# Gated delta-rule attention over eight heads, then a routed-expert feed-forward

A Trainium2 kernel in raw Bass, and a series of changes to it. Each change is traced through the code, then its result is given.

The kernel runs eight attention heads through a software pipeline: in each of eleven steps, as far as these heads exist, head A is projected and normalised, head B has its 128 by 128 triangular matrices inverted, head C is scanned over four chunks, and head E is scaled and added to the output. PE does the products in eight PSUM banks, ACT and DVE move and gate the results, Pool solves the 32 by 32 diagonal blocks, and SP moves data by DMA. Per-head buffers such as `TT`, `qE` and `vtok` exist twice and are reused every second head. Five instruction streams are written by hand, and only counting semaphores order them; some counts get one extra at the start from `raise_once`. A feed-forward part with routed experts follows after the last head.

## The inputs

The reference program's inputs, by name, type and shape:

~~~text
x: float32 [4, 256, 256]
ctx_512: float32 [4, 256, 64]
L0_attn_Wq: float32 [256, 1024]
L0_attn_Wk: float32 [256, 2048]
L0_attn_Wv: float32 [256, 2048]
L0_attn_Wb: float32 [256, 16]
L0_attn_Wa: float32 [256, 8]
L0_attn_A_log: float32 [8]
L0_attn_dt_bias: float32 [8]
L0_attn_conv_q_w: float32 [1024, 1, 4]
L0_attn_conv_k_w: float32 [2048, 1, 4]
L0_attn_conv_v_w: float32 [2048, 1, 4]
L0_attn_Wg: float32 [256, 1024]
L0_attn_norm_w: float32 [128]
L0_attn_Wo: float32 [1024, 256]
L0_xattn_Wq: float32 [64, 64]
L0_xattn_Wk: float32 [64, 64]
L0_xattn_gamma_raw: float32 []
L0_ffn_gate_w: float32 [8, 256]
L0_ffn_base_gate_up: float32 [256, 1408]
L0_ffn_base_down: float32 [704, 256]
L0_ffn_expert_gate_up: float32 [8, 256, 1408]
L0_ffn_expert_down: float32 [8, 704, 256]
~~~

## The kernel

This version passes the check below. Parts that the changes do not touch are left out, as marked.

~~~python
from contextlib import ExitStack
import numpy as np
import concourse.bass as bass
from concourse import mybir
F32 = mybir.dt.float32
ALU = mybir.AluOpType
ACT = mybir.ActivationFunctionType
P = 128
BATCH, SEQ, HID = 4, 256, 256
T = BATCH * SEQ
KT_H = HID // P
TT_N = T // P
HEADS, DH = 8, 128
STEPS = 64
CH = SEQ // STEPS
MU = 2 * STEPS
BC = BATCH * CH
NB = 32
BLOCKS = MU // NB
HALF = NB // 2
CONV = 4
EPS = 1e-5
CTX = 64
TOPK = int(SEQ * 0.3)
ROUNDS = -(-TOPK // 8)
LN_EXP = "natural_log_exp_and_others"
K_PROJ = 10
EXPERTS = 8
JOBS = 2 * T // P + EXPERTS - 1
SLOT_TILES = JOBS + JOBS % 2
# ... lines 31 to 52 left out
MASKS = mask_table()
MASK_AT = {}
# ... lines 55 to 58 left out
MASK_W = _at
def some(v):
    return not isinstance(v, int) or v > 0
class Head:
    def __init__(self, h, par, use):
        self.h, self.par, self.use = h, par, use
def run_heads(step):
    head = lambda h: Head(h, h % 2, h // 2) if 0 <= h < HEADS else None
    for s in range(HEADS + 3):
        step(head(s), head(s - 1), head(s - 2), head(s - 3))
# ... lines 69 to 77 left out
LEVEL_KINDS = ("p32", "t32", "x32", "p64", "t64")
ITEMS = b_items()
B_ITEMS = len(ITEMS)
AT = {item: i for i, item in enumerate(ITEMS)}
QK_END = AT["qk", BATCH - 1] + 1
V_END = AT["vtok", BATCH - 1] + 1
PRE = 3 * BATCH
PER_HEAD = {k: sum(1 for kind, _ in ITEMS if kind == k) for k in dict(ITEMS)}
LEVEL_SLOT = {8: ("p32",), 9: ("t32",), 10: ("x32",), 11: ("p64",)}
def attention(nc, ctx, t, dram):
    sb, sem = t["sb"], t["sem"]
    masks = sb("masks", [P, MASK_W])
    def mask(name, rows=P):
        at, n = MASK_AT[name]
        return masks[0:rows, at:at + n]
# ... lines 93 to 108 left out
    normw = sb("normw", [P, 1])
    wbuf = [sb(f"wbuf{i}", [P, KT_H, 5, DH]) for i in range(2)]
    wo = [sb(f"wo{i}", [P, HID]) for i in range(2)]
    wg = [sb(f"wg{i}", [P, KT_H, DH]) for i in range(2)]
    cwh = [sb(f"cwh{i}", [P, 5, CONV]) for i in range(2)]
    sh = [sb(f"sh{i}", [P, 4, BC]) for i in range(2)]
    kT = [sb(f"kT{i}", [P, BATCH, CH, MU]) for i in range(2)]
    qE = [sb(f"qE{i}", [P, BATCH, CH, STEPS]) for i in range(2)]
    vtok = [sb(f"vtok{i}", [P, BATCH, CH, DH]) for i in range(2)]
    mq = [sb(f"mq{i}", [P, BATCH, CH, STEPS]) for i in range(2)]
    gate = [sb(f"gate{i}", [P, T]) for i in range(2)]
    y = [sb(f"y{i}", [P, 2, SEQ]) for i in range(2)]
    kraw = sb("kraw", [P, 2 * T])
    qraw = sb("qraw", [P, T])
    vraw = sb("vraw", [P, 2 * T])
    ksum = sb("ksum", [P, BC])
    kn = sb("kn", [P, BC])
    beta_n = sb("beta_n", [P, BC])
    minus_beta = sb("minus_beta", [P, BC])
    qn = sb("qn", [P, HEADS, TT_N])
    factor = sb("factor", [P, TT_N])
    kend = sb("kend", [P, BATCH, CH, DH])
    osq = sb("osq", [P, T])
    sq = [osq[:, i * 512:(i + 1) * 512] for i in range(2)]
    gm = sb("gm", [STEPS, BC, STEPS])
    dx = sb("dx", [P, BC, STEPS])
    ex = sb("ex", [P, BC, STEPS])
    dm = sb("dm", [P, BC, STEPS])
    aT = sb("aT", [P, BATCH, CH, MU])
    TT = [sb(f"TT{i}", [P, BATCH, CH, MU]) for i in range(2)]
    X1 = sb("X1", [P, BC, STEPS])
    P32 = sb("P32", [P, BC, NB])
    XP = sb("XP", [P, BC, STEPS])
    blk = sb("blk", [P, NB, NB])
    inv = sb("inv", [P, HALF, NB])
    term = sb("term", [P, 136])
    a_blocks = nc.dram_tensor("a_blocks", (BC * BLOCKS * NB * NB,), F32, kind="Internal").ap()
    inverses = nc.dram_tensor("inverses", (BC * BLOCKS * NB * NB,), F32, kind="Internal").ap()
    R = sb("R", [P, BATCH, DH])
    U = R
    S = sb("S", [P, BATCH, DH])
    oT = sb("oT", [P, BATCH, SEQ])
    og = oT[:, :, :].rearrange("p b t -> p (b t)")
    bankA, bankB, bankC = t["banks"][0:2], t["banks"][2:6], t["banks"][6:8]
    zs = vraw[0:STEPS, 0:BC * 24].rearrange("p (n c) -> p n c", c=24)
    zt = vraw[0:STEPS, 512:512 + 768].rearrange("p (i n) -> p i n", i=3)
    flat = [w[:, :, :, :].rearrange("p b c n -> p (b c n)") for w in (aT, TT[0], TT[1])]
    hT, kcT = flat[0][0:CTX, 0:T], flat[0][0:CTX, T:2 * T]
    qcT, ctok = flat[1][0:CTX, 0:T], flat[1][:, T:T + 512]
# ... lines 158 to 197 left out
    proj_done = sem("proj_done")
    gate_mm = sem("gate_mm")
    evac_done = sem("evac_done")
    conv_step = sem("conv_step")
    silu_done = sem("silu_done")
    gate_done = sem("gate_done")
    gm_done = sem("gm_done")
    dmat_done = sem("dmat_done")
    dexp_done = sem("dexp_done")
    dm_done = sem("dm_done")
    sq_done = sem("sq_done")
    norm_mm = sem("norm_mm")
    sums_done = sem("sums_done")
    beta_step = sem("beta_step")
    kn_done = sem("kn_done")
    osums_done = sem("osums_done")
    factor_done = sem("factor_done")
    qe_done = sem("qe_done")
    b_mm = sem("b_mm")
    at_done = sem("at_done")
    qk_used = sem("qk_used")
    kend_done = sem("kend_done")
    vtok_done = sem("vtok_done")
    p32_done = sem("p32_done")
    t32_done = sem("t32_done")
    x32_done = sem("x32_done")
    p64_done = sem("p64_done")
    tt_done = sem("tt_done")
    tt_zero = sem("tt_zero")
    zeros_done = sem("zeros_done")
    a_out = sem("a_out")
# ... lines 229 to 235 left out
    r_done = sem("r_done")
    u_mm = sem("u_mm")
    u_done = sem("u_done")
    o_mm = sem("o_mm")
# ... lines 240 to 251 left out
    wo_in = [wo_in0, wo_in1]
    raised = {"pe": [o_mm, oss_mm, u_mm, wo_mm], "dve": [acc_done, og_step], "act": [osq_done]}
    def raise_once(eng, who):
        for n in raised[who]:
            eng.sem_inc(n, 1)
    left = {"gram": at_done, "qk": qk_used, "kend": kend_done, "vtok": vtok_done, "p32": p32_done, "t32": t32_done, "x32": x32_done, "p64": p64_done, "t64": tt_done}
    def a_free(pe, kind, i, h):
        if kind == "decay":
            if i < 2:
                if some(h):
                    pe.wait_ge(sums_done, 6 * h - 1 + i)
            else:
                pe.wait_ge(dexp_done, 4 * h + i - 1)
        elif kind == "proj":
            if i < 2:
                pe.wait_ge(dexp_done, 4 * h + 3 + i)
            elif i < 7:
                pe.wait_ge(conv_step, 30 * h + 3 * i - 3)
            else:
                pe.wait_ge(conv_step, 30 * h + 3 * i)
        elif kind == "norm":
            if i == 0:
                pe.wait_ge(conv_step, 30 * h + 18)
            elif i < 4:
                pe.wait_ge(sums_done, 6 * h + i)
            elif some(h):
                pe.wait_ge(gate_done, 2 * h - 5 + i)
            elif i == 4:
                pe.wait_ge(conv_step, 30 * h + 30)
            else:
                pe.wait_ge(sums_done, 6 * h + 4)
        elif isinstance(h, int) and h == HEADS - 1:
            pe.wait_ge(sums_done, 6 * HEADS - 1 + i)
        elif i == 0:
            pe.wait_ge(conv_step, 30 * (h + 1) + 30)
        else:
            pe.wait_ge(sums_done, 6 * (h + 1) + 4)
    proj_bank = lambda p: p % 2 if p < 6 else 0
    norm_bank = lambda i: 1 if i < 4 else i % 2
    def b_free(pe, idx, h):
        if idx >= 4:
            kind, k = ITEMS[idx - 4]
            pe.wait_ge(left[kind], PER_HEAD[kind] * h + k + 1)
        elif not isinstance(h, int) or h > 0:
            kind, k = ITEMS[idx - 4 + B_ITEMS]
            pe.wait_ge(left[kind], PER_HEAD[kind] * (h - 1) + k + 1)
    def sync_program(sp):
# ... lines 299 to 312 left out
        for i in range(4):
            if some(8 + i):
                sp.wait_ge(ctx_used, 8 + i)
            sp.dma_start(dram["sim"][2 * i:2 * i + 2].rearrange("n p m -> p n m"),
                         simout[:, i * 512:(i + 1) * 512].rearrange("p (n m) -> p n m", n=2)).then_inc(sim_out, 16)
        sp.wait_ge(sim_out, 64)
        diag = a_blocks.rearrange("(n q r i) -> q r n i", n=BC, q=BLOCKS, r=NB)
        blocks = a_blocks.rearrange("(p x) -> p x", x=NB * NB)
        solved = inverses.rearrange("(p r k i) -> k p r i", k=2, r=HALF, i=NB)
        back = inverses.rearrange("(n q r i) -> q r n i", n=BC, q=BLOCKS, r=NB)
        def gather(B):
            sp.wait_ge(at_done, 4 * B.h + 4)
            for q in range(BLOCKS):
                rows_ = slice(q * NB, (q + 1) * NB)
                sp.dma_start(diag[q], aT[rows_, :, :, rows_].rearrange("p b c n -> p (b c) n")).then_inc(a_out, 16)
            sp.wait_ge(a_out, 16 * BLOCKS * (B.h + 1))
            for k in range(2):
                sp.dma_start(blk[k * STEPS:(k + 1) * STEPS, :, :].rearrange("p r i -> p (r i)"), blocks).then_inc(blk_in, 16)
        def scatter(B):
            sp.wait_ge(inv_done, B.h + 1)
            for k in range(2):
                sp.dma_start(solved[k], inv[k * STEPS:(k + 1) * STEPS, :, :]).then_inc(inv_out, 16)
            sp.wait_ge(inv_out, 32 * (B.h + 1))
            if B.h < 2:
                sp.wait_ge(tt_zero, B.h + 1)
            else:
                sp.wait_ge(u_mm, 4 * (B.h - 1) + 1)
            for q in range(BLOCKS):
                rows_ = slice(q * NB, (q + 1) * NB)
                sp.dma_start(TT[B.par][rows_, :, :, rows_].rearrange("p b c n -> p (b c) n"), back[q]).then_inc(tt_in, 16)
        def step(A, B, C, E):
            if B:
                gather(B)
            if A:
                if A.h >= 2:
                    sp.wait_ge(topk_step, 2 * ROUNDS * (A.h - 1))
                sp.dma_start(simw[A.par][:, :], dram["sim"][A.h]).then_inc(sim_in[A.par], 16)
                if A.h >= 2:
                    sp.wait_ge(proj_done, K_PROJ * (A.h - 1))
                for i, (w, j) in enumerate((("Wq", 0), ("Wk", 0), ("Wk", 1), ("Wv", 0), ("Wv", 1))):
                    src = dram[w].rearrange("(k p) (j h n) -> p k j h n", p=P, n=DH, h=HEADS)[:, :, j, A.h, :]
                    sp.dma_start(wbuf[A.par][:, :, i, :], src).then_inc(w_in[A.par], 16)
            if B:
                scatter(B)
                if B.h >= 2:
                    sp.wait_ge(wo_mm, 4 * (B.h - 1) + 1)
                sp.dma_start(wg[B.par][:, :, :], dram["Wg"].rearrange("(k p) (h n) -> h p k n", p=P, n=DH)[B.h]).then_inc(wo_in[B.par], 16)
                sp.dma_start(wo[B.par][:, :], dram["Wo"].rearrange("(h p) n -> h p n", p=P)[B.h]).then_inc(wo_in[B.par], 16)
            if B and B.h == 0:
                sp.wait_ge(zero_done, 1)
                for m in range(SLOT_TILES):
                    sp.dma_start(dram["slots_x"][m], zero).then_inc(slots_zeroed, 16)
        run_heads(step)
    PROJ = [1, 2, 0, 3, 4]
# ... lines 367 to 390 left out
    def context_copies(act):
        dst = [hT[:, 0:512], hT[:, 512:T], wqkT, qcT[:, 0:512], qcT[:, 512:T], kcT[:, 0:512], kcT[:, 512:T]] \
            + [simout[:, i * 512:(i + 1) * 512] for i in range(4)]
        for i, d in enumerate(dst):
            act.wait_ge(ctx_mm, i + 1)
            rows_, cols = d.shape[0], d.shape[1]
            nc.scalar.activation(d, bankC[i % 2][0:rows_, 0:cols], ACT.Copy).then_inc(ctx_used, 1)
    def tensor_program(pe):
        mm = nc.tensor.matmul
# ... lines 400 to 425 left out
        def proj(A, p):
# ... lines 427 to 430 left out
            for kt in range(KT_H):
                last = mm(bankA[proj_bank(p)][:, :], wbuf[A.par][:, kt, wblk, :], xnT[:, kt, (p % 2) * 512:(p % 2 + 1) * 512],
                          start=kt == 0, stop=kt == 1)
            last.then_inc(proj_done, 1)
        def gates(B):
            pe.wait_ge(wo_in[B.par], 32 * (B.use + 1))
            for i in range(2):
                a_free(pe, "gate", i, B.h)
                for kt in range(KT_H):
                    last = mm(bankA[i][:, :], wg[B.par][:, kt, :], xnT[:, kt, i * 512:(i + 1) * 512], start=kt == 0, stop=kt == 1)
                last.then_inc(gate_mm, 1)
        def decays(A, these):
            pe.wait_ge(gm_done, A.h + 1)
            for i in these:
                a_free(pe, "decay", i, A.h)
                mm(bankA[i % 2][:, :], mask("rest" if i < 2 else "ones", STEPS),
                   gm[:, (i % 2) * 8:(i % 2 + 1) * 8, :].rearrange("p n t -> p (n t)"),
                   start=True, stop=True).then_inc(dmat_done, 1)
        def norm(A, i):
            pe.wait_ge(sq_done, 6 * A.h + i + 1)
            a_free(pe, "norm", i, A.h)
            for c in range(4):
                last = mm(bankA[norm_bank(i)][:, c:c + 1], sq[i % 2][:, c * P:(c + 1) * P], ones[:, 0:1], start=True, stop=True)
            last.then_inc(norm_mm, 1)
        def b_item(idx, B):
            kind, n = ITEMS[idx]
            h, par, bank = B.h, B.par, bankB[(B_ITEMS * B.h + idx) % 4]
            b_free(pe, idx, h)
            if kind in ("gram", "qk", "vtok", "kend"):
                b = n
                if kind != "kend" and b == 0:
                    pe.wait_ge(silu_done, 10 * h + 10)
                if kind == "kend" and b == 0:
                    pe.wait_ge(kt_copied, 4 * h + 4)
                for c in range(CH):
                    out = bank[:, c * P:(c + 1) * P]
                    kc = kraw[:, (b * CH + c) * MU:(b * CH + c + 1) * MU]
                    if kind == "gram":
                        last = mm(out, kc, kc, start=True, stop=True)
                    elif kind == "qk":
                        at = (b * CH + c) * STEPS
                        last = mm(bank[:, c * STEPS:(c + 1) * STEPS], kc, qraw[:, at:at + STEPS], start=True, stop=True)
                    elif kind == "kend":
                        last = nc.tensor.transpose(out, kT[par][:, b, c, :], ident)
                    else:
                        at = (b * CH + c) * MU
                        last = nc.tensor.transpose(out, vraw[:, at:at + MU], ident)
                last.then_inc(b_mm, 1)
                return
            if kind == "p32":
                pe.wait_ge(at_done, 4 * h + 2 * n + 2)
                pe.wait_ge(x1_done, 2 * h + 2)
            elif kind == "t32":
                pe.wait_ge(p32_done, 2 * h + n + 1)
            elif kind == "x32":
                pe.wait_ge(t32_done, 2 * h + n + 1)
            elif kind == "p64":
                pe.wait_ge(x32_done, 2 * h + n + 1)
            else:
                pe.wait_ge(p64_done, 2 * h + n + 1)
            for k in range(BC // 2):
                m = n * (BC // 2) + k
                a_m, t_m = aT[:, m // CH, m % CH, :], TT[par][:, m // CH, m % CH, :]
                cols = slice(k * STEPS, (k + 1) * STEPS)
                if kind == "p32":
                    last = mm(bank[:, cols], a_m, X1[:, m, :], start=True, stop=True)
                elif kind == "t32":
                    last = mm(bank[0:32, cols], P32[:, m, :], t_m.rearrange("p (g s c) -> p g s c", s=2, c=32)[:, :, 1, :], start=True, stop=True)
                elif kind == "x32":
                    last = nc.tensor.transpose(bank[0:64, cols], t_m[0:64, 0:64], ident[0:64, 0:64])
                elif kind == "p64":
                    last = mm(bank[64:128, cols], a_m[0:64, 64:128], XP[0:64, m, :], start=True, stop=True)
                else:
                    last = mm(bank[0:64, cols], XP[64:128, m, :], t_m[64:128, 64:128], start=True, stop=True)
            last.then_inc(b_mm, 1)
        def scan(C, slot):
# ... lines 507 to 514 left out
            if ph == 1:
# ... lines 516 to 523 left out
                for b in range(BATCH):
                    if c > 0:
                        pe.wait_ge(r_done, 12 * h + 4 * (c - 1) + b + 1)
                    last = mm(bankC[1][:, b * P:(b + 1) * P], TT[par][:, b, c, :], R[:, b, :] if c else vtok[par][:, b, c, :],
                              start=True, stop=True)
                last.then_inc(u_mm, 1)
            if ph == 2:
                pe.wait_ge(u_done, 4 * h + c + 1)
                if c == 0:
                    pe.wait_ge(qe_done, 2 * h + 2)
                for b in range(BATCH):
                    out = bankC[1][:, b * STEPS:(b + 1) * STEPS]
                    if c > 0:
                        mm(out, S[:, b, :], qE[par][:, b, c, :], start=True, stop=False)
                    last = mm(out, U[:, b, :], mq[par][:, b, c, :], start=c == 0, stop=True)
                last.then_inc(o_mm, 1)
                if c < CH - 1:
                    for b in range(BATCH):
                        last = mm(bankC[0][:, b * P:(b + 1) * P], kend[:, b, c, :], U[:, b, :], start=True, stop=True)
                    last.then_inc(s_mm, 1)
        def out_sums(C):
            pe.wait_ge(o_done, 4 * C.h + 4)
            pe.wait_ge(osq_done, C.h + 2)
            for n in range(TT_N):
                last = mm(bankC[0][:, n:n + 1], osq[:, n * P:(n + 1) * P], ones[:, 0:1], start=True, stop=True)
            last.then_inc(oss_mm, 1)
        def out_proj(C):
            pe.wait_ge(og_step, C.h + 2)
            pe.wait_ge(osums_done, C.h + 1)
            for n in range(4):
                if n >= 2:
                    if some(4 * C.h + n - 1):
                        pe.wait_ge(acc_done, 4 * C.h + n)
                for k in range(2):
                    tile = 2 * n + k
                    last = mm(bankC[n % 2][:, k * HID:(k + 1) * HID], og[:, tile * P:(tile + 1) * P], wo[C.par][:, :],
                              start=True, stop=True)
                last.then_inc(wo_mm, 1)
        def step(A, B, C, E):
            if B:
                for idx in range(PRE):
                    b_item(idx, B)
            if E:
                out_sums(E)
            if A:
                decays(A, (0, 1))
            if E:
                out_proj(E)
            for slot in range(12):
                if B:
                    for kind in LEVEL_SLOT.get(slot, ()):
                        for u in range(PER_HEAD[kind]):
                            b_item(AT[kind, u], B)
                if A and slot == 0:
                    decays(A, (2, 3))
                if C:
                    scan(C, slot)
                if A and slot < 10:
                    proj(A, slot)
                if B and slot == 10:
                    gates(B)
                if A and slot >= 6:
                    norm(A, slot - 6)
            if B:
                for idx in range(AT["kend", 0], B_ITEMS):
                    b_item(idx, B)
        run_heads(step)
    def scalar_program(act):
# ... lines 592 to 606 left out
        n1, n2 = BC * HEADS, BC * HEADS * 2
        a(zs[:, :, :], bankA[0][0:STEPS, 0:BC * 24].rearrange("p (n c) -> p n c", c=24), ACT.Copy).then_inc(sp_step, 1)
        act.wait_ge(sp_step, 3)
        a(zt[:, 1, 0:n1], zt[:, 1, 0:n1], ACT.Exp).then_inc(sp_step, 1)
# ... lines 611 to 645 left out
        def gates(B):
            if isinstance(B.h, int) and B.h == 0:
                act.wait_ge(slots_zeroed, 16 * SLOT_TILES)
            for i in range(2):
                if some(2 * B.h + 1 + i):
                    act.wait_ge(gate_mm, 2 * B.h + 1 + i)
                if not isinstance(B.h, int) or B.h >= 2:
                    act.wait_ge(og_step, B.h)
                a(gate[B.par][:, i * 512:(i + 1) * 512], bankA[i][:, :], ACT.Silu).then_inc(gate_done, 1)
        def decays(A, these):
            nc.scalar.preload_act_table_set(LN_EXP)
            for i in these:
# ... lines 658 to 664 left out
                dst = (dx if i < 2 else ex)[:, (i % 2) * 8:(i % 2 + 1) * 8, :]
                a(dst.rearrange("p n t -> p (n t)"), bankA[i % 2][:, :], ACT.Exp).then_inc(dexp_done, 1)
        def square(A, i):
            if i >= 2:
# ... lines 669 to 672 left out
            src = kraw[:, i * 512:(i + 1) * 512] if i < 4 else qraw[:, (i - 4) * 512:(i - 3) * 512]
            a(sq[i % 2], src, ACT.Square).then_inc(sq_done, 1)
        def out_square(C, head):
            act.wait_ge(o_done, 4 * C.h + 4)
            act.wait_ge(oss_mm, C.h + 1)
            act.wait_ge(norm_mm, 6 * head + 6)
            a(osq[:, :], oT[:, :, :].rearrange("p b t -> p (b t)"), ACT.Square).then_inc(osq_done, 1)
        def keep_k(B):
            for b in range(BATCH):
# ... lines 682 to 687 left out
        def copy_b(idx, B):
# ... lines 689 to 693 left out
            if kind == "vtok":
                b = n
                if b == 0:
                    act.wait_ge(kn_done, B.h + 1)
                    if B.h >= 2:
                        act.wait_ge(u_mm, 4 * (B.h - 1) + 1)
                for c in range(CH):
                    last = a(vtok[B.par][:, b, c, :], bank[:, c * P:(c + 1) * P], ACT.Copy, scale=kn[:, b * CH + c:b * CH + c + 1])
# ... lines 702 to 729 left out
        def step(A, B, C, E):
            if B:
                for idx in range(PRE):
                    copy_b(idx, B)
            if A:
                decays(A, (0, 1))
            if B:
                keep_k(B)
            for slot in range(12):
                if B:
                    for kind in LEVEL_SLOT.get(slot, ()):
                        for u in range(PER_HEAD[kind]):
                            copy_b(AT[kind, u], B)
                if A and slot == 0:
                    decays(A, (2, 3))
                if C:
                    scan(C, slot)
                if A and slot < 10:
                    evac(A, slot)
                if A and 1 <= slot <= 10:
                    silu(A, slot - 1)
                if B and slot == 10:
                    gates(B)
                if A and 5 <= slot <= 10:
                    square(A, slot - 5)
            if B:
                for u in range(2):
                    copy_b(AT["t64", u], B)
            if C:
                out_square(C, A.h if A else HEADS - 1)
        run_heads(step)
    def vector_program(dve):
# ... lines 762 to 793 left out
        def conv(A, p):
            dve.wait_ge(evac_done, 10 * A.h + p + 1)
            cb = PROJ[p // 2]
            src = bankA[proj_bank(p)][:, :].rearrange("p (b t) -> p b t", b=2)
            for k in range(1, CONV):
                if k > 1:
# ... lines 800 to 808 left out
                                       in1=y[p % 2][:, :, k:], op0=ALU.mult, op1=ALU.add).then_inc(conv_step, 1)
        def topk(A, k):
            w = simw[A.par][:, :]
            if k == 2 * ROUNDS - 1:
                at = (TOPK - 1) % 8
                ins = v.tensor_copy(thr[:, A.h:A.h + 1], m8[:, at:at + 1])
            elif k % 2 == 0:
                ins = v.max(out=m8[:, :], in_=w)
            else:
                ins = v.match_replace(out=w, in_to_replace=m8[:, :], in_values=w, imm_value=-3.0e38)
            ins.then_inc(topk_step, 1)
        def norm_sum(A, i):
            dve.wait_ge(norm_mm, 6 * A.h + i + 1)
            bank = bankA[norm_bank(i)][:, 0:4]
            if i < 4:
                if i == 0 and some(A.h):
                    dve.wait_ge(kn_done, A.h)
                v.tensor_scalar(ksum[:, 4 * i:4 * i + 4], bank, 1e-24, None, ALU.max).then_inc(sums_done, 1)
            else:
                v.tensor_scalar(qn[:, :, (i - 4) * 4:(i - 3) * 4][:, A.h, :], bank, 1e-24, DH * EPS, ALU.max, ALU.mult).then_inc(sums_done, 1)
        def fold_beta(A):
            if some(A.h):
                dve.wait_ge(dm_done, 2 * A.h)
                dve.wait_ge(sh_done, A.h)
            dve.wait_ge(sums_done, 6 * A.h + 4)
            v.reciprocal(beta_n[:, :], ksum[:, :]).then_inc(beta_step, 1)
            dve.wait_ge(beta_step, 3 * A.h + 1)
            v.scalar_tensor_tensor(out=minus_beta[:, :], in0=beta_n[:, :], scalar=-1.0, in1=scal[:, :, 3, :][:, A.h, :], op0=ALU.mult,
                                   op1=ALU.mult).then_inc(beta_step, 1)
            dve.wait_ge(beta_step, 3 * A.h + 2)
            v.tensor_tensor(beta_n[:, :], beta_n[:, :], scal[:, :, 3, :][:, A.h, :], ALU.mult).then_inc(beta_step, 1)
        def evac_b(idx, B):
            kind, n = ITEMS[idx]
            b = n
            if kind not in ("gram", "qk", "kend"):
                return
            dve.wait_ge(b_mm, B_ITEMS * B.h + idx + 1)
            bank = bankB[(B_ITEMS * B.h + idx) % 4][:, :]
            if kind == "gram":
                if b == 0:
                    dve.wait_ge(dm_done, 2 * B.h + 2)
                v.tensor_tensor(aT[:, b, :, :].rearrange("p c (t j) -> p (c t) j", j=2), bank.rearrange("p (t j) -> p t j", j=2),
                                dx[:, b * CH:(b + 1) * CH, :].rearrange("p c (n a) -> p (c n) a", a=1).to_broadcast([P, CH * STEPS, 2]),
                                ALU.mult).then_inc(at_done, 1)
# ... lines 853 to 864 left out
        def turn_blocks(B):
# ... lines 866 to 871 left out
            for g in range(2):
                rows_ = slice(2 * g * NB, (2 * g + 1) * NB)
                v.transpose(X1[rows_, :, g * NB:(g + 1) * NB], tt[rows_, :, rows_]).then_inc(x1_done, 1)
        def scan(C, slot):
            c, ph = slot // 3, slot % 3
# ... lines 877 to 884 left out
            if ph == 1:
                dve.wait_ge(u_mm, 4 * h + c + 2)
                if c == 0:
                    if some(4 * h):
                        dve.wait_ge(o_mm, 4 * h + 1)
                v.tensor_tensor(U[:, :, :], bankC[1][:, :].rearrange("p (b n) -> p b n", b=BATCH),
                                sh[par][:, 3, :].rearrange("p (b c a) -> p b c a", b=BATCH, a=1)[:, :, c, :].to_broadcast([P, BATCH, DH]),
                                ALU.mult).then_inc(u_done, 1)
            if ph == 2 and c < CH - 1:
                dve.wait_ge(s_mm, 3 * h + c + 1)
                for b in range(BATCH):
                    if c == 0:
                        v.tensor_copy(S[:, b, :], bankC[0][:, b * P:(b + 1) * P]).then_inc(s_done, 1)
                    else:
                        v.scalar_tensor_tensor(out=S[:, b, :], in0=S[:, b, :], scalar=sh[par][:, 2, b * CH + c:b * CH + c + 1],
                                               in1=bankC[0][:, b * P:(b + 1) * P], op0=ALU.mult, op1=ALU.add).then_inc(s_done, 1)
        def out_gate(C):
            dve.wait_ge(osq_done, C.h + 2)
            v.scalar_tensor_tensor(out=og[:, :], in0=oT[:, :, :].rearrange("p b t -> p (b t)"), scalar=normw[:, 0:1],
                                   in1=gate[C.par][:, :], op0=ALU.mult, op1=ALU.mult).then_inc(og_step, 1)
        def out_rms(E):
            dve.wait_ge(oss_mm, E.h + 2)
            v.scalar_tensor_tensor(out=factor[:, :], in0=bankC[0][:, 0:TT_N], scalar=1.0 / DH, in1=qn[:, E.h, :],
                                   op0=ALU.mult, op1=ALU.add).then_inc(osums_done, 1)
        def out_add(E):
            dve.wait_ge(factor_done, E.h + 1)
            for n in range(4):
                dve.wait_ge(wo_mm, 4 * E.h + n + 2)
                for k in range(2):
                    tile = 2 * n + k
                    last = v.scalar_tensor_tensor(out=acc[:, tile, :], in0=bankC[n % 2][:, k * HID:(k + 1) * HID],
                                                  scalar=factor[:, tile:tile + 1], in1=acc[:, tile, :], op0=ALU.mult, op1=ALU.add)
                last.then_inc(acc_done, 1)
        def step(A, B, C, E):
            if B:
                for idx in range(PRE):
                    evac_b(idx, B)
            if E:
                out_rms(E)
                out_add(E)
            for slot in range(12):
                if B:
                    if slot == 7:
                        turn_blocks(B)
                if C:
                    scan(C, slot)
                if A and slot < 10:
                    conv(A, slot)
                if A and slot >= 6:
                    norm_sum(A, slot - 6)
                if A and slot == 9:
                    fold_beta(A)
            if B:
                for b in range(BATCH):
                    evac_b(AT["kend", b], B)
            if C:
                out_gate(C)
        run_heads(step)
    def gpsimd_program(pool):
# ... lines 944 to 949 left out
        pool.wait_ge(scal_done, 4)
        g.tensor_scalar(scal[:, :, 0, :], scal[:, :, 0, :], -1.0, None, ALU.mult).then_inc(scal_done, 1)
        pool.wait_ge(scal_done, 5)
        def start(A):
            h = A.h
            if not isinstance(h, int) or h >= 2:
                if some(30 * (h - 1)):
                    pool.wait_ge(conv_step, 30 * (h - 1))
            g.tensor_copy(cwh[A.par][:, :, :].rearrange("p a k -> p (a k)"),
                          cw[:, :, :, :].rearrange("p h a k -> p h (a k)")[:, h, :]).then_inc(cwh_done, 1)
            if some(4 * h):
                pool.wait_ge(dmat_done, 4 * h)
            g.tensor_tensor(gm[:, :, :], g_sb[:, h, :].rearrange("p (n a) -> p n a", a=1).to_broadcast([STEPS, BC, STEPS]),
                            mask("upto", STEPS).rearrange("p (a n) -> p a n", a=1).to_broadcast([STEPS, BC, STEPS]),
                            ALU.mult).then_inc(gm_done, 1)
        def norm(A):
            pool.wait_ge(sums_done, 6 * A.h + 4)
            if some(4 * A.h):
                pool.wait_ge(vtok_done, 4 * A.h)
            g.tensor_tensor(kn[:, :], ksum[:, :], half.to_broadcast([P, BC]), ALU.pow).then_inc(kn_done, 1)
        def out_rms(E):
            pool.wait_ge(osums_done, E.h + 1)
            g.tensor_tensor(factor[:, :], factor[:, :], minus_half.to_broadcast([P, TT_N]), ALU.pow).then_inc(factor_done, 1)
        def decays(A):
            h = A.h
# ... lines 975 to 979 left out
        def fold_beta(A):
            h = A.h
            pool.wait_ge(dm_done, 2 * h + 1)
            pool.wait_ge(beta_step, 3 * h + 3)
            g.tensor_tensor(dx[:, :, :], dx[:, :, :], minus_beta[:, :].rearrange("p (n a) -> p n a", a=1).to_broadcast([P, BC, STEPS]),
                            ALU.mult).then_inc(dm_done, 1)
        def scalars(A):
            h = A.h
            if not isinstance(h, int) or h >= 2:
                pool.wait_ge(r_done, 12 * (h - 1))
                pool.wait_ge(u_done, 4 * (h - 1))
# ... lines 991 to 994 left out
        def q_decay(A):
            for i in range(2):
                pool.wait_ge(silu_done, 10 * A.h + 5 + i)
                if i == 0:
                    pool.wait_ge(dexp_done, 4 * A.h + 4)
                    if not isinstance(A.h, int) or A.h >= 2:
                        if some(4 * (A.h - 1)):
                            pool.wait_ge(o_mm, 4 * (A.h - 1) + 1)
                g.tensor_tensor(qE[A.par][:, 2 * i:2 * i + 2, :, :].rearrange("p b c t -> p (b c t)"), qraw[:, i * 512:(i + 1) * 512],
                                ex[:, i * 8:(i + 1) * 8, :].rearrange("p n t -> p (n t)"), ALU.mult).then_inc(qe_done, 1)
        def clear(B):
            if B.h == 0:
                pool.wait_ge(ctx_used, 11)
            else:
                pool.wait_ge(sim_out, 64)
            g.memset(TT[B.par][:, :, :, :].rearrange("p b c n -> p (b c n)"), 0.0).then_inc(tt_zero, 1)
        def invert(B):
            n = 3 + 2 * (NB - 1) - 1
            if B.h:
                pool.wait_ge(inv_out, 32 * B.h)
            g.memset(inv[:, :, :], 0.0).then_inc(inv_step, 1)
            pool.wait_ge(inv_step, n * B.h + 1)
            for k in range(2):
                half_ = inv[k * STEPS:(k + 1) * STEPS, :, :]
                g.affine_select(out=half_, in_=half_, pattern=[[-2, HALF], [1, NB]], compare_op=ALU.not_equal, fill=1.0, base=-k,
                                channel_multiplier=0).then_inc(inv_step, 1)
            pool.wait_ge(blk_in, 32 * (B.h + 1))
            for j in range(NB - 1):
                r, k = j // 2 + 1, NB - 1 - j
                step_term = term[:, 0:r * k].rearrange("p (r i) -> p r i", i=k)
                pool.wait_ge(inv_step, n * B.h + 2 * j + 3)
                g.tensor_tensor(step_term, inv[:, 0:r, j:j + 1].to_broadcast([P, r, k]), blk[:, j:j + 1, j + 1:].to_broadcast([P, r, k]),
                                ALU.mult).then_inc(inv_step, 1)
                pool.wait_ge(inv_step, n * B.h + 2 * j + 4)
                g.tensor_tensor(inv[:, 0:r, j + 1:], inv[:, 0:r, j + 1:], step_term, ALU.add).then_inc(inv_done if j == NB - 2 else inv_step, 1)
        def step(A, B, C, E):
            if B and B.h < 2:
                clear(B)
            if A:
                start(A)
            if E:
                out_rms(E)
            if B:
                invert(B)
            if A:
                decays(A)
                norm(A)
                fold_beta(A)
                scalars(A)
                q_decay(A)
        run_heads(step)
    return {"sync": sync_program, "pe": tensor_program, "act": scalar_program, "dve": vector_program, "pool": gpsimd_program}
FF = 704
FFH = FF // 2
FT = -(-FF // P)
FT_ROWS = [min(P, FF - k * P) for k in range(FT)]
WAYS = EXPERTS + 1
BACK_EARLY = 8
BASE_FIRST = 6
def feed_forward(nc, t, dram):
# ... lines 1055 to 1146 left out
    def free(eng):
        eng.wait_ge(t["acc_done"], 4 * HEADS + 1)
# ... lines 1149 to 1154 left out
        def fetch(m, par, use):
            if not isinstance(m, int) or m >= 2:
                sp.wait_ge(f_at_mm, 2 * (m + BASE_FIRST) - 6)
            sp.dma_start(xg[par][:, :], dram["slots_x"][m]).then_inc(xg_in[par], 16)
# ... lines 1159 to 1179 left out
        def store(m, par):
            sp.wait_ge(f_y, m + 1)
            sp.dma_start(dram["slots_y"][m], yb[par][:, :]).then_inc(y_out[par], 16)
# ... lines 1183 to 1198 left out
    def tensor_program(pe):
# ... lines 1200 to 1232 left out
        def ranks():
            pe.wait_ge(f_picked, 1)
            m = picked[:, 0, :, :].rearrange("p n e -> p (n e)")
            mm(dn[1][:, 64:128], later, m, start=True, stop=True)
            mm(dn[1][:, 128:192], ones_m, m, start=True, stop=True).then_inc(f_rank_mm, 1)
        def gate_up(job, xt, e, part):
            for c in (2 * part, 2 * part + 1):
# ... lines 1240 to 1245 left out
        def base(job, n):
            pe.wait_ge(f_w_landed, 1)
            return lambda part: gate_up(job, x2T[:, :, n * P:(n + 1) * P], 0, part)
        def routed(m, par):
            e = pe.value_load(expi[0:1, m:m + 1] if isinstance(m, int) else expi[0:1, bass.ds(m, 1)], min_val=0, max_val=EXPERTS - 1)
            pe.wait_ge(f_w_landed, e + 2)
            pe.wait_ge(f_xgt, 2 * m + 2)
            return (lambda part: gate_up(m + BASE_FIRST, xgT[par], e + 1, part)), e + 1
        def turn_job(job, par, e, products, turn=None):
            if products:
                products(0)
# ... lines 1257 to 1306 left out
    def scalar_program(act):
# ... lines 1308 to 1314 left out
        def inv_std(i):
            if some(TT_N * (i + 1)):
                act.wait_ge(f_mv, TT_N * (i + 1))
            a(lnv[:, :], mv[:, i, :, 1], ACT.Ln, bias=eps).then_inc(f_rstd, 1)
            act.wait_ge(f_rstd, 2 * i + 1)
            a(rstd[:, i, :], lnv[:, :], ACT.Exp, scale=-0.5).then_inc(f_rstd, 1)
# ... lines 1321 to 1329 left out
        def silu(job, half):
            act.wait_ge(f_gu_mm, 4 * job + 2 * half + 1)
            if some(job):
                act.wait_ge(f_act, 2 * job - 1 + half)
            a(sg[:, half, :], gu[2 * half][:, 0:FFH], ACT.Silu).then_inc(f_silu, 1)
        def copy_t(job, par, turn=None):
            if not isinstance(job, int) or job >= 2:
                act.wait_ge(f_dn_mm, job - 1)
            for half in range(2):
# ... lines 1339 to 1343 left out
                else:
                    a(aT[:, par, 3:5, :].rearrange("p k c -> p (k c)"), tr[1][:, 0:2 * P], ACT.Copy)
                    a(aT[0:FT_ROWS[-1], par, 5, :], tr[1][0:FT_ROWS[-1], 2 * P:3 * P], ACT.Copy).then_inc(f_at, 1)
        def turn_job(job, par, turn=None):
            silu(job + 1, 0)
            copy_t(job, par, turn)
            silu(job + 1, 1)
# ... lines 1351 to 1365 left out
        def link(ins):
            count[0] += 1
            ins.then_inc(chain, 1)
            dve.wait_ge(chain, count[0])
# ... lines 1370 to 1423 left out
        def weigh():
            dve.wait_ge(f_exp, 1)
            link(v.tensor_scalar(small[:, 2, :], small[:, 1, :], 1.0, None, ALU.add))
            link(v.reciprocal(small[:, 2, :], small[:, 2, :]))
            link(v.tensor_tensor(small[:, 3, :], small[:, 1, :], small[:, 2, :], ALU.mult))
# ... lines 1429 to 1464 left out
        def add_base(job, n):
            dve.wait_ge(f_dn_mm, job + 1)
            v.tensor_tensor(acc[:, n, :], dn[job % 2][:, 0:HID], acc[:, n, :], ALU.add).then_inc(f_add, 1)
        def keep_routed(m, par, use):
            dve.wait_ge(f_dn_mm, m + BASE_FIRST + 1)
            dve.wait_ge(y_out[par], 16 * use + 1)
            v.tensor_copy(yb[par][:, :], dn[par][:, 0:HID]).then_inc(f_y, 1)
            dve.wait_ge(f_y, m + 1)
            dve.sem_inc(f_add, 1)
# ... lines 1474 to 1507 left out
    def gpsimd_program(pool):
# ... lines 1509 to 1514 left out
        for n in range(TT_N):
            for j in range(2):
                g.indirect_dma_start(out=rows_x, out_offset=bass.IndirectOffsetOnAxis(ap=slot[:, j, n:n + 1], axis=0),
                                     in_=xn2[:, n, :], in_offset=None).then_inc(f_scattered, 16)
        pool.wait_ge(y_out[0], 16 * ((JOBS + 1) // 2) + 1)
        pool.wait_ge(y_out[1], 16 * (JOBS // 2) + 1)
# ... lines 1521 to 1526 left out
def build(nc, dram):
    with ExitStack() as ctx:
        t = {}
        t["sem"] = lambda name: ctx.enter_context(nc.semaphore(name))
        t["banks"] = [ctx.enter_context(nc.psum_tensor(f"bank{i}", [P, 512], F32)) for i in range(8)]
        keep = lambda name, shape, dt=F32: ctx.enter_context(nc.sbuf_tensor(name, shape, dt))
        t["acc"] = keep("acc", [P, TT_N, HID])
        t["thr"] = keep("thr", [P, TT_N])
        with ExitStack() as first:
            t["sb"] = lambda name, shape, dt=F32: first.enter_context(nc.sbuf_tensor(name, shape, dt))
# ... lines 1537 to 1541 left out
        def _(sp):
            one["sync"](sp)
            two["sync"](sp)
        @block.tensor
        def _(pe):
            one["pe"](pe)
            two["pe"](pe)
        @block.scalar
        def _(act):
            one["act"](act)
            two["act"](act)
        @block.vector
        def _(dve):
            one["dve"](dve)
            two["dve"](dve)
        @block.gpsimd
        def _(pool):
            one["pool"](pool)
            two["pool"](pool)
NAMES = {"x": "x", "ctx": "ctx_512", "Wcq": "L0_xattn_Wq", "Wck": "L0_xattn_Wk", "gamma": "L0_xattn_gamma_raw",
# ... lines 1562 to 1566 left out
def kernel(**inputs):
# ... lines 1568 to 1573 left out
    for short, name in NAMES.items():
# ... lines 1575 to 1578 left out
        dram[short] = nc.dram_tensor(f"in_{short}", a.shape, _mybir.dt.from_np(a.dtype), kind="ExternalInput").ap()
    table = _np.concatenate([MASKS[k] for k in MASKS], axis=1)
    arrays["in_masks"] = table
    dram["masks"] = nc.dram_tensor("in_masks", table.shape, F32, kind="ExternalInput").ap()
    dram["sim"] = nc.dram_tensor("similarities", (TT_N, P, SEQ), F32, kind="Internal").ap()
    dram["slots_x"] = nc.dram_tensor("slots_x", (SLOT_TILES, P, HID), F32, kind="Internal").ap()
    dram["slots_y"] = nc.dram_tensor("slots_y", (JOBS, P, HID), F32, kind="Internal").ap()
    dram["out"] = nc.dram_tensor("out_0", (BATCH, SEQ, HID), F32, kind="ExternalOutput").ap()
# ... lines 1587 to 1590 left out
~~~

## The check

Each version is built for the chip and then run in the instruction-level simulator with its race detector on. The run must end, and the outputs must be finite and agree with the reference within bounds. A version can fail by a data race (a PSUM bank conflict among them), a semaphore race, a deadlock, NaN or inf, wrong values, a read of memory that it has not written, or a refusal by the build. The simulator fills memory that was never written with NaN and refuses most reads of bytes that still belong to an earlier tile.

## Change 1, to the kernel above

~~~diff
--- before.py
+++ after.py
@@ -333,10 +333,7 @@
             for k in range(2):
                 sp.dma_start(solved[k], inv[k * STEPS:(k + 1) * STEPS, :, :]).then_inc(inv_out, 16)
             sp.wait_ge(inv_out, 32 * (B.h + 1))
-            if B.h < 2:
-                sp.wait_ge(tt_zero, B.h + 1)
-            else:
-                sp.wait_ge(u_mm, 4 * (B.h - 1) + 1)
+            sp.wait_ge(tt_zero, B.h + 1)
             for q in range(BLOCKS):
                 rows_ = slice(q * NB, (q + 1) * NB)
                 sp.dma_start(TT[B.par][rows_, :, :, rows_].rearrange("p b c n -> p (b c) n"), back[q]).then_inc(tt_in, 16)
@@ -1005,9 +1002,12 @@
         def clear(B):
             if B.h == 0:
                 pool.wait_ge(ctx_used, 11)
+            elif B.h == 1:
+                pool.wait_ge(sim_out, 64)
             else:
-                pool.wait_ge(sim_out, 64)
-            g.memset(TT[B.par][:, :, :, :].rearrange("p b c n -> p (b c n)"), 0.0).then_inc(tt_zero, 1)
+                pool.wait_ge(u_mm, 4 * (B.h - 1) + 1)
+            stale = TT[B.par][:, :, :, 3 * NB:].rearrange("p b c n -> p (b c) n")
+            g.memset(stale if B.h >= 2 else TT[B.par][:, :, :, :].rearrange("p b c n -> p (b c n)"), 0.0).then_inc(tt_zero, 1)
         def invert(B):
             n = 3 + 2 * (NB - 1) - 1
             if B.h:
@@ -1028,7 +1028,7 @@
                 pool.wait_ge(inv_step, n * B.h + 2 * j + 4)
                 g.tensor_tensor(inv[:, 0:r, j + 1:], inv[:, 0:r, j + 1:], step_term, ALU.add).then_inc(inv_done if j == NB - 2 else inv_step, 1)
         def step(A, B, C, E):
-            if B and B.h < 2:
+            if B:
                 clear(B)
             if A:
                 start(A)
~~~

The change calls clear for every head, has it zero only columns 96 to 127 of TT from the third head on after a wait on u_mm, and makes scatter always wait on tt_zero. Two things are to be checked: whether every stale TT block that a product reads before it is rewritten lies in the zeroed columns, and whether the memset follows the last reads of TT[B.par] by head B.h - 2.

From the third head on, the kernel above reuses TT with no clearing and passes the check, so columns 0 to 95 enter the products with the same bytes as there. The `t32` matmuls read columns 32 to 63 and 96 to 127 through `[:, :, 1, :]`, over all 128 partitions, before `t64` has run. `stale` takes `3 * NB:`, columns 96 to 127, in all partitions, batches and chunks. These columns start at zero, the state in which heads 0 and 1 begin.

`u_mm` counts 4 per head on top of the 1 from `raise_once`, so `4 * (B.h - 1) + 1` marks the last scan matmul of head B.h - 2 that reads `TT`. PE matmuls complete in program order and that head's `t32`, `x32` and `t64` came earlier, so its PE reads are over. `scalars`, one Pool step before, has waited for `u_done` at `4 * (B.h - 1)`, so this wait blocks nothing. `clear` raises `tt_zero` once per head, and `scatter` writes after B.h + 1 of them.

Verdict: it passes the check.

Result: the version passed the check.

## Change 2, to the kernel above

~~~diff
--- before.py
+++ after.py
@@ -273,7 +273,7 @@
             if i == 0:
                 pe.wait_ge(conv_step, 30 * h + 18)
             elif i < 4:
-                pe.wait_ge(sums_done, 6 * h + i)
+                pass
             elif some(h):
                 pe.wait_ge(gate_done, 2 * h - 5 + i)
             elif i == 4:
~~~

The change removes the PE's wait on sums_done before the norm matmuls with i from 1 to 3. Two things are to be checked: whether each norm_sum has read bankA[1][:, 0:4] before the next norm writes those columns, and whether each sq buffer is rewritten by square only after the norm matmuls that read it.

Norms 0 to 3 all take `norm_bank(i)` 1 and write `bankA[1][:, 0:4]`; `norm_sum` reads these columns on DVE and then raises `sums_done`. For head 0, norm 1 is now held by `pe.wait_ge(sq_done, 6 * A.h + i + 1)`, 2, an ACT count, and by what PE waited for earlier. The newest DVE count among those is the one for projection 7, `conv_step` at 21, the third step of conv 6. In slot 6 DVE runs `conv` first and `norm_sum(A, 0)` after it, so 21 says nothing about that read.

Norm 1 can therefore write bank 1 while DVE still reads it. The Trainium skill, "PSUM — Partial Sum Buffer", states that a PE write and a VectorE read in one bank and quadrant at the same time collide. Here even the columns are the same, so norm 0's sums can be lost.

The sq buffers go from ACT to PE, and the removed wait named a DVE count that guarded the bank. The unordered pair on bank 1 is a data race.

Verdict: it fails with a data race.

Result: the version failed with a data race.

~~~text
PsumBankConflict: PSUM bank conflict (core 0): PE WRITE(bank1) and the earlier DVE READ(bank1) both use PSUM bank 1, partitions 0-31, and nothing orders them: the earlier instruction is DVE instruction #67 and engine PE is only synchronized with DVE instructions through #66. Two engines may not access one 2048-byte PSUM bank within the same 32-partition quadrant at the same time, reads included and whether or not their bytes overlap (here partitions 0-127 on DVE and 0-127 on PE): the bank is one single-ported RAM per partition and the hardware does not arbitrate. On trn2 the NEFF runs to completion and NRT reports TRAINIUM_NC_ERROR_TYPE_PSUM_COLLISION (NRT_EXEC_COMPLETED_WITH_ERR, code 1004), a colliding read can return corrupted data and a colliding Activation or DVE write is mostly dropped; measured for every pairing of a PE write, an Activation read or write and a DVE read or write in one block, clean across quadrants and across banks. Order the two with a semaphore wait, or put them on different banks. (neuron-cc's scheduler fences such pairs, in a pass concourse does not run; Tile serializes the accesses to each PSUM bank.)
[cut]
~~~

## Change 3, on top of change 1

~~~diff
--- before.py
+++ after.py
@@ -124,9 +124,11 @@
     ksum = sb("ksum", [P, BC])
     kn = sb("kn", [P, BC])
     beta_n = sb("beta_n", [P, BC])
+    turned = sb("turned", [P, 512])
     minus_beta = sb("minus_beta", [P, BC])
     qn = sb("qn", [P, HEADS, TT_N])
     factor = sb("factor", [P, TT_N])
+    oturned = sb("oturned", [P, 2 * P])
     kend = sb("kend", [P, BATCH, CH, DH])
     osq = sb("osq", [P, T])
     sq = [osq[:, i * 512:(i + 1) * 512] for i in range(2)]
@@ -207,10 +209,12 @@
     dm_done = sem("dm_done")
     sq_done = sem("sq_done")
     norm_mm = sem("norm_mm")
+    turn_done = sem("turn_done")
     sums_done = sem("sums_done")
     beta_step = sem("beta_step")
     kn_done = sem("kn_done")
     osums_done = sem("osums_done")
+    osums_turned = sem("osums_turned")
     factor_done = sem("factor_done")
     qe_done = sem("qe_done")
     b_mm = sem("b_mm")
@@ -273,7 +277,7 @@
             if i == 0:
                 pe.wait_ge(conv_step, 30 * h + 18)
             elif i < 4:
-                pe.wait_ge(sums_done, 6 * h + i)
+                pass
             elif some(h):
                 pe.wait_ge(gate_done, 2 * h - 5 + i)
             elif i == 4:
@@ -446,8 +450,10 @@
         def norm(A, i):
             pe.wait_ge(sq_done, 6 * A.h + i + 1)
             a_free(pe, "norm", i, A.h)
-            for c in range(4):
-                last = mm(bankA[norm_bank(i)][:, c:c + 1], sq[i % 2][:, c * P:(c + 1) * P], ones[:, 0:1], start=True, stop=True)
+            at = i * P if i < 4 else 0
+            for q in range(4):
+                last = mm(bankA[norm_bank(i)][32 * q:32 * q + 32, at:at + P], ones[:, 0:32],
+                          sq[i % 2].rearrange("p (c t) -> p c t", t=P)[:, :, 32 * q:32 * q + 32], start=True, stop=True)
             last.then_inc(norm_mm, 1)
         def b_item(idx, B):
             kind, n = ITEMS[idx]
@@ -541,8 +547,9 @@
         def out_sums(C):
             pe.wait_ge(o_done, 4 * C.h + 4)
             pe.wait_ge(osq_done, C.h + 2)
-            for n in range(TT_N):
-                last = mm(bankC[0][:, n:n + 1], osq[:, n * P:(n + 1) * P], ones[:, 0:1], start=True, stop=True)
+            for q in range(4):
+                last = mm(bankC[0][32 * q:32 * q + 32, 0:2 * P], ones[:, 0:32],
+                          osq[:, :].rearrange("p (n t) -> p n t", t=P)[:, :, 32 * q:32 * q + 32], start=True, stop=True)
             last.then_inc(oss_mm, 1)
         def out_proj(C):
             pe.wait_ge(og_step, C.h + 2)
@@ -815,14 +822,21 @@
                 ins = v.match_replace(out=w, in_to_replace=m8[:, :], in_values=w, imm_value=-3.0e38)
             ins.then_inc(topk_step, 1)
         def norm_sum(A, i):
+            if i < 3:
+                return
             dve.wait_ge(norm_mm, 6 * A.h + i + 1)
-            bank = bankA[norm_bank(i)][:, 0:4]
-            if i < 4:
-                if i == 0 and some(A.h):
+            n = 16 if i == 3 else 4
+            if A.h or i > 3:
+                dve.wait_ge(sums_done, 6 * A.h + (0 if i == 3 else i))
+            v.transpose(turned[:, 0:32 * n], bankA[norm_bank(i)][:, 0:32 * n]).then_inc(turn_done, 1)
+            dve.wait_ge(turn_done, 3 * A.h + i - 2)
+            got = turned[:, 0:32 * n].rearrange("p (n r) -> p n r", r=32)[:, :, 0]
+            if i == 3:
+                if some(A.h):
                     dve.wait_ge(kn_done, A.h)
-                v.tensor_scalar(ksum[:, 4 * i:4 * i + 4], bank, 1e-24, None, ALU.max).then_inc(sums_done, 1)
+                v.tensor_scalar(ksum[:, :], got, 1e-24, None, ALU.max).then_inc(sums_done, 4)
             else:
-                v.tensor_scalar(qn[:, :, (i - 4) * 4:(i - 3) * 4][:, A.h, :], bank, 1e-24, DH * EPS, ALU.max, ALU.mult).then_inc(sums_done, 1)
+                v.tensor_scalar(qn[:, :, (i - 4) * 4:(i - 3) * 4][:, A.h, :], got, 1e-24, DH * EPS, ALU.max, ALU.mult).then_inc(sums_done, 1)
         def fold_beta(A):
             if some(A.h):
                 dve.wait_ge(dm_done, 2 * A.h)
@@ -901,7 +915,9 @@
                                    in1=gate[C.par][:, :], op0=ALU.mult, op1=ALU.mult).then_inc(og_step, 1)
         def out_rms(E):
             dve.wait_ge(oss_mm, E.h + 2)
-            v.scalar_tensor_tensor(out=factor[:, :], in0=bankC[0][:, 0:TT_N], scalar=1.0 / DH, in1=qn[:, E.h, :],
+            v.transpose(oturned[:, :], bankC[0][:, 0:2 * P]).then_inc(osums_turned, 1)
+            dve.wait_ge(osums_turned, E.h + 1)
+            v.scalar_tensor_tensor(out=factor[:, :], in0=oturned[:, :].rearrange("p (n r) -> p n r", r=32)[:, :, 0], scalar=1.0 / DH, in1=qn[:, E.h, :],
                                    op0=ALU.mult, op1=ALU.add).then_inc(osums_done, 1)
         def out_add(E):
             dve.wait_ge(factor_done, E.h + 1)
~~~

The change computes the norm and output sums as 32-row matmuls, turns them with DVE transposes into turned and oturned, and raises sums_done by four at i == 3. Two things are to be checked: whether column 0 of each transposed block holds the sum of the token its partition stands for, and whether each transpose into turned or oturned is ordered after the previous read of that buffer.

Norm i multiplies `ones[:, 0:32]` by columns 32q to 32q + 31 of each 128-column chunk c. All 32 rows of quadrant q then hold, at column `at` + 32c + t, the sum for column 128c + 32q + t. DVE transposes 32 by 32 blocks, so this sum lands on partition 32q + t, column 0 of block 4i + c, or of block c for i 4 and 5, where `[:, :, 0]` takes it in the old order of `ksum` and `qn`. Norms 0 to 3 fill separate quarters of the bank and DVE reads only after `norm_mm` 6h + 4. `out_sums` does the same with 8 blocks.

`sums_done` gains 4 + 1 + 1 = 6 per head, so the other waits on it keep their counts. Before the transposes into `turned` DVE waits for 6h, 6h + 4 and 6h + 5, each the count of the preceding read; head 0 has none at i == 3. For `oturned`, the previous head's `out_add` waited on `factor_done`, which Pool raises after that head's `osums_done`, the count of the read. Each write follows its read.

Verdict: it passes the check.

Result: the version passed the check.

## Change 4, on top of change 3

~~~diff
--- before.py
+++ after.py
@@ -337,7 +337,10 @@
             for k in range(2):
                 sp.dma_start(solved[k], inv[k * STEPS:(k + 1) * STEPS, :, :]).then_inc(inv_out, 16)
             sp.wait_ge(inv_out, 32 * (B.h + 1))
-            sp.wait_ge(tt_zero, B.h + 1)
+            if B.h < 2:
+                sp.wait_ge(tt_zero, B.h + 1)
+            else:
+                sp.wait_ge(u_mm, 4 * (B.h - 1) + 1)
             for q in range(BLOCKS):
                 rows_ = slice(q * NB, (q + 1) * NB)
                 sp.dma_start(TT[B.par][rows_, :, :, rows_].rearrange("p b c n -> p (b c) n"), back[q]).then_inc(tt_in, 16)
@@ -915,6 +918,8 @@
                                    in1=gate[C.par][:, :], op0=ALU.mult, op1=ALU.mult).then_inc(og_step, 1)
         def out_rms(E):
             dve.wait_ge(oss_mm, E.h + 2)
+            if E.h:
+                dve.wait_ge(osums_done, E.h)
             v.transpose(oturned[:, :], bankC[0][:, 0:2 * P]).then_inc(osums_turned, 1)
             dve.wait_ge(osums_turned, E.h + 1)
             v.scalar_tensor_tensor(out=factor[:, :], in0=oturned[:, :].rearrange("p (n r) -> p n r", r=32)[:, :, 0], scalar=1.0 / DH, in1=qn[:, E.h, :],
~~~

The change makes scatter wait on u_mm instead of tt_zero from the third head on, and adds a wait on osums_done before the transpose into oturned. Two things are to be checked: whether clear's memset of TT is ordered before scatter's DMAs into the same columns, and whether the added wait names a count already owed by the previous head.

`scatter` first waits `sp.wait_ge(inv_done, B.h + 1)`. Pool raises that count with the last `tensor_tensor` of `invert(B)`, which `step` issues after `clear(B)`. Both instructions cover 128 partitions, each Q7 core takes its queue in order, and the count rises when all eight cores are done. So `inv_done` at B.h + 1 covers the memset of columns 96 to 127 without `tt_zero`; heads 0 and 1 keep the latter. `u_mm` at `4 * (B.h - 1) + 1` marks the last read of `TT` in head B.h - 2's scan, which `clear` itself waited for before its memset, so SP is not held up.

`osums_done` rises once per head, by the `scalar_tensor_tensor` in `out_rms` that reads `oturned`. When head E.h comes to its transpose, heads 0 to E.h - 1 have issued theirs in earlier steps of the same DVE stream. That makes E.h counts, none of them from the transpose that waits, and head 0 skips the line. The wait names exactly the read that must precede the write.

Verdict: it passes the check.

Result: the version passed the check.

## Change 5, on top of change 3

~~~diff
--- before.py
+++ after.py
@@ -277,7 +277,7 @@
             if i == 0:
                 pe.wait_ge(conv_step, 30 * h + 18)
             elif i < 4:
-                pass
+                pe.wait_ge(sums_done, 6 * h + i)
             elif some(h):
                 pe.wait_ge(gate_done, 2 * h - 5 + i)
             elif i == 4:
@@ -915,6 +915,8 @@
                                    in1=gate[C.par][:, :], op0=ALU.mult, op1=ALU.mult).then_inc(og_step, 1)
         def out_rms(E):
             dve.wait_ge(oss_mm, E.h + 2)
+            if E.h:
+                dve.wait_ge(osums_done, E.h)
             v.transpose(oturned[:, :], bankC[0][:, 0:2 * P]).then_inc(osums_turned, 1)
             dve.wait_ge(osums_turned, E.h + 1)
             v.scalar_tensor_tensor(out=factor[:, :], in0=oturned[:, :].rearrange("p (n r) -> p n r", r=32)[:, :, 0], scalar=1.0 / DH, in1=qn[:, E.h, :],
~~~

The change restores the PE's wait on sums_done before the norm matmuls with i from 1 to 3, and adds a wait on osums_done before the transpose into oturned. Two things are to be checked: whether osums_done reaches E.h without needing that transpose, and whether sums_done can reach 6 * h + i before the matmuls that wait for it are issued.

`osums_done` rises once in each `out_rms`, by its last instruction. The added line asks for E.h, owed by heads 0 to E.h - 1, and head 0 skips it, so no transpose waits for itself. E is first a head in step 3.

In step 0 `sums_done` is 0. `norm_sum` returns for i < 3 and raises the count by 4 only at i == 3, after `norm_mm` has reached 4. PE issues norm 0 in slot 6; in slot 7, behind `proj(A, 7)`, norm 1 waits for `sums_done` at 1. `norm_mm` stands at 1, and norms 2 and 3 lie behind norm 1 on PE.

The halt closes through the projections. `proj(A, 8)` also lies behind norm 1, so `proj_done` stays at 8. ACT's `evac(A, 8)` has no ninth projection to carry, so `evac_done` stays at 8. DVE stands in `conv(A, 8)` at `10 * A.h + p + 1`, 9, one slot before `norm_sum(A, 3)`. DVE waits for ACT, ACT for PE, and PE for DVE: deadlock.

Verdict: it deadlocks.

Result: the version deadlocked.

~~~text
DeadlockException: Deadlock detected!
simulate(): machine quiescent with 30 timeline(s) still parked — deadlock:
  Core 0: DVE waits for ACT, ACT waits for PE, PE waits for DVE.
  The program has branches, so an instruction said to be still to come may never run.
  Core 0: DVE is stuck at I-6143 (EventSemaphore, just before kernel.py:812): evac_done (Sem135) is 8 and must be >= 9. ACT I-4604 (Activation, kernel.py:630) would add 1, but comes 1 instruction after I-4603, where ACT is stuck; 71 more instructions would add to it.
  Core 0: ACT is stuck at I-4603 (EventSemaphore, just before kernel.py:630): proj_done (Sem133) is 8 and must be >= 9. PE I-614 (Matmult, kernel.py:433) would add 1, but comes 5 instructions after I-608, where PE is stuck
~~~

## Change 6, on top of change 3

~~~diff
--- before.py
+++ after.py
@@ -826,8 +826,6 @@
                 return
             dve.wait_ge(norm_mm, 6 * A.h + i + 1)
             n = 16 if i == 3 else 4
-            if A.h or i > 3:
-                dve.wait_ge(sums_done, 6 * A.h + (0 if i == 3 else i))
             v.transpose(turned[:, 0:32 * n], bankA[norm_bank(i)][:, 0:32 * n]).then_inc(turn_done, 1)
             dve.wait_ge(turn_done, 3 * A.h + i - 2)
             got = turned[:, 0:32 * n].rearrange("p (n r) -> p n r", r=32)[:, :, 0]
~~~

The change removes the DVE's wait on sums_done before each transpose into turned in norm_sum. Two things are to be checked: whether the transpose at i == 3 is ordered after the previous head's last read of turned, and whether the transposes at i == 4 and i == 5 are each ordered after the tensor_scalar before them that reads turned.

At i == 3 of a head h > 0, DVE waits for `norm_mm` at 6h + 4. PE issued those norms after `decays`, where `a_free` took `sums_done` at 6h, the count of the previous head's last read of `turned`. Head 0 has no earlier read, so this transpose is ordered.

At i == 4 DVE has passed `fold_beta` in slot 9, whose wait for `sums_done` at 6h + 4 covers the `tensor_scalar` of i == 3. At i == 5 of head 0 no such wait lies between: slot 10 ends with the `tensor_scalar` of i == 4, and slot 11 waits only for `norm_mm` at 6. PE's norm 5 was held by `sums_done` at 4, the count of i == 3, and by `sq_done`; the read at i == 4 would make it 5. `turn_done` at 2 covers just the transpose before that read. The drain between two DVE instructions is a gap between starts and no fence, so the transpose writes `turned[:, 0:128]` unordered with the read of columns 0, 32, 64 and 96: a data race.

Verdict: it fails with a data race.

Result: the version failed with a data race.

~~~text
RaceCondition: Single-core race (core 0)
WRITE(turned) without proper synchronization with prior op READ(turned) which is DVE instruction #88, but this WRITE is only synchronized with DVE instructions through #87.
Prior Instruction I-6151 : DVE TensorScalarPtr wait:S[turn_done]>=2 out=[dt.float32@qn_set:[[64, 128], [1, 4]]] in=[dt.float32@turned_set:[[512, 128], [32, 4]], 0.000000000000000000000001, 0.00128] op0=AluOpType.max reverse0=False op1=AluOpType.mult reverse1=False apply_transpose=False is_tensor_scalar_addr=False is_scalar_tensor_tensor=False is_tensor_tensor_scan=False negate_second_output=False  update:S[sums_done]++1
Current Instruction I-6153 : DVE StreamTranspose wait:S[norm_mm]>=6 out=[dt.float32@turned_set:[[512, 128], [1, 128]]] in=[dt.float32@bank1_set:[[512, 128], [1, 128]]]  update:S[turn_done]++1
~~~
